# A change to a kernel

A Trainium2 kernel in raw Bass. Each change is traced through the code before it is run; then its result is given, and at the end why.

## The inputs

From the reference program:

~~~python
kernel_name = 'mk_cond_resid_d2_seqx_r4_9ea1a3'
_drawn_inputs = setup_inputs
def setup_inputs(seed: int=0):
    np.random.seed(seed)
    _w = jnp.asarray
    def _rec_inputs():
        import jax
        import jax.numpy as jnp
        _rk = jax.random.key(seed)
        x = -7.109e-05 + 0.9999 * jax.random.normal(jax.random.fold_in(_rk, 1), (8, 256, 1024), jnp.float32)
        _lenS = 256 - jax.random.randint(jax.random.fold_in(_rk, 7), (8,), 0, max(1, 256 // 4) + 1, jnp.int32)
        _lenS2 = 256 - jax.random.randint(jax.random.fold_in(_rk, 8), (8,), 0, max(1, 256 // 4) + 1, jnp.int32)
        itok_B_1_14 = jax.random.randint(jax.random.fold_in(_rk, 11), (8,), 1, 15, jnp.int32)
        itok_B_0_7 = jax.random.randint(jax.random.fold_in(_rk, 12), (8,), 0, 8, jnp.int32)
        return (x, itok_B_1_14, itok_B_0_7)
    x, itok_B_1_14, itok_B_0_7 = _rec_inputs()
    def _L0_cond_setup():
        import jax, jax.numpy as jnp
        import numpy as np
        B, S, D_IN = (8, 512, 1024)
        A, D_OUT = (16, 1024)
        key = jax.random.key(seed)
        k1, k2, k3 = jax.random.split(key, 3)
        x = jax.random.normal(k1, (B, S, D_IN), dtype=jnp.float32)
        weight = jax.random.normal(k2, (A, D_OUT, D_IN), dtype=jnp.float32) * 0.02
        adapter_ids = jax.random.randint(k3, (B,), 0, A, dtype=jnp.int64)
        return {'x': x, 'weight': weight, 'adapter_ids': adapter_ids}
    _L0_cond_all = _L0_cond_setup()
    _L0_cond_in = {k: v for k, v in _L0_cond_all.items() if k in ('weight',)}
    del _L0_cond_all
    def _L1_cond_setup():
        import jax, jax.numpy as jnp
        import numpy as np
        TOP_K = 2
        LANG_BIAS = 5.0
        SCALING = 32.0 / 16.0
        LANGUAGE_PAD_ID = -1
        key = jax.random.key(seed)
        ks = jax.random.split(key, 6)
        B, T, D, O, E, R = (4, 512, 1024, 1024, 8, 16)
        x = jax.random.normal(ks[0], (B, T, D), dtype=jnp.float32)
        language_ids = jax.random.randint(ks[1], (B,), 0, E).astype(jnp.int64)
        W = jax.random.normal(ks[2], (O, D), dtype=jnp.float32) * (1.0 / np.sqrt(D))
        Wr = jax.random.normal(ks[3], (E, D), dtype=jnp.float32) * (1.0 / np.sqrt(D))
        A = jax.random.normal(ks[4], (E, R, D), dtype=jnp.float32) * (1.0 / np.sqrt(D))
        Bm = jax.random.normal(ks[5], (O, R), dtype=jnp.float32) * 0.0
        Bm = jnp.broadcast_to(Bm, (E, O, R)) + jax.random.normal(ks[5], (E, O, R), dtype=jnp.float32) * 0.02
        return {'x': x, 'language_ids': language_ids, 'W': W, 'Wr': Wr, 'A': A, 'B': Bm}
    _L1_cond_all = _L1_cond_setup()
    _L1_cond_in = {k: v for k, v in _L1_cond_all.items() if k in ('W', 'Wr', 'A', 'B')}
    del _L1_cond_all
    return {'x': x, 'itok_B_1_14': itok_B_1_14, 'itok_B_0_7': itok_B_0_7, 'L0_cond_weight': _L0_cond_in['weight'], 'L1_cond_W': _L1_cond_in['W'], 'L1_cond_Wr': _L1_cond_in['Wr'], 'L1_cond_A': _L1_cond_in['A'], 'L1_cond_B': _L1_cond_in['B']}
def setup_inputs(seed=0):
    import zlib
    import numpy as np
    out = dict(_drawn_inputs(seed))
    spreads = {}
    factors = {'L1_cond_Wr': 2.95}
    for name, (base, spread) in spreads.items():
        noise = np.random.default_rng([zlib.crc32(name.encode()), seed]).standard_normal(out[name].shape)
        drawn = base * np.exp(spread * noise) if base else spread * noise
        out[name] = jnp.asarray(drawn.astype(out[name].dtype))
    for name, factor in factors.items():
        out[name] = (out[name] * factor).astype(out[name].dtype)
    return out
~~~

## The kernel

This version passes the check below. Parts that the changes do not touch are left out, as marked.

~~~python
from contextlib import ExitStack
import concourse.bass as bass
from concourse import mybir
F32 = mybir.dt.float32
F32R = mybir.dt.float32r
BF16 = mybir.dt.bfloat16
I32 = mybir.dt.int32
U32 = mybir.dt.uint32
ALU = mybir.AluOpType
ACT = mybir.ActivationFunctionType
P = 128
NB = 8
TOK = 256
D = 1024
K = D // P
OT = D // P
NE = 8
R = 16
ER = NE * R
NT = TOK // P
LANG_BIAS = 5.0
OUT_N = [256, 384, 384]
ROW = D + ER + NE
TURN = OUT_N[0]
AR = ER + NE
H = ROW // 2
Q = H // 2
KC = K // 2
HK = KC * P
RING = 6
XP = 4
COLD = 8
WARM = 6
ASIS = 2
STEPS = 9
B11, B21, B22, T1, T2, T3, T4 = range(7)
B12 = T4
PLAIN = 1
A11, A12, A22 = range(3)
S2, S3, S1, S4 = range(4)
A21 = S4
CD, CX, CC, CB = 0, 2, 4, 6
PRODUCTS = ["P1", "P2", "P6", "P7", "P4", "P5", "P3"]
SNAPS = ["s1", "u2", "u3", "p5"]
def diagonal(k):
    at = (ROW - TURN + k * P) if k * P < TURN else (AR + k * P - TURN)
    if at + P <= H:
        return [(0, at, 0, P)]
    if at >= H:
        return [(1, at - H, 0, P)]
    return [(0, at, 0, H - at), (1, 0, H - at, P - H + at)]
def build(nc, xT, adapter_ids, lang_ids, w_adapt, w_res, b_lora, out):
    with ExitStack() as ctx:
        def sb(name, shape, dt=F32):
            return ctx.enter_context(nc.sbuf_tensor(name, shape, dt))
# ... lines 56 to 59 left out
        def sem(name):
            return ctx.enter_context(nc.semaphore(name))
        w_at, w_hl, w_raw = [], [], []
# ... lines 63 to 72 left out
        x_hl, s_hl = sb_two("x_hl", [P, K, 2, TOK], F32R, "s_hl", [P, 4, 2, KC, P], F32R)
        x_raw = sb("x_raw", [P, K, TOK])
        y_hl = sb("y_hl", [P, 3, 2, KC, P], F32R)
        out_sb = sb("out_sb", [P, NT, ROW])
        ident = sb("ident", [P, P])
# ... lines 78 to 92 left out
        ps = ctx.enter_context(nc.psum_tensor("ps", [P, 8, 512], F32))
# ... lines 94 to 96 left out
        first_in = [sem(f"first_in{i}") for i in range(2)]
        early_in = [sem(f"early_in{i}") for i in range(2 * OT - RING)]
        w_in = [sem(f"w_in{k}") for k in range(K)]
        t_in = [sem(f"t_in{k}") for k in range(KC)]
        t4_in = [sem(f"t4_in{k}") for k in range(KC)]
        b_in = sem("b_in")
        zeros_set = sem("zeros_set")
        consts = sem("consts")
        bias_done = sem("bias_done")
        w_diag = sem("w_diag")
        t_diag = sem("t_diag")
        t4_diag = sem("t4_diag")
        w_high = sem("w_high")
        w_split = sem("w_split")
        b_high = sem("b_high")
        b_split = sem("b_split")
        t_sum = sem("t_sum")
        t4_sum = sem("t4_sum")
        t_high = [sem(f"t_high{i}") for i in range(4)]
        t_split = [sem(f"t_split{i}") for i in range(4)]
        x_high = sem("x_high")
# ... lines 118 to 120 left out
        half_done = sem("half_done")
        y_part = sem("y_part")
        y_sum = sem("y_sum")
        y_high = sem("y_high")
        y_split = sem("y_split")
        a21_high = sem("a21_high")
        a21_split = sem("a21_split")
        plain_done = sem("plain_done")
        s_sum = sem("s_sum")
        s_high = sem("s_high")
        s_split = sem("s_split")
# ... lines 132 to 144 left out
        def products_by(b, name, run):
            return (b - PLAIN) * 14 + PRODUCTS.index(name) * 2 + run + 1
        def snaps_by(b, name, run):
            return (b - PLAIN) * 8 + SNAPS.index(name) * 2 + run + 1
        def wait_evac(engine, b, piece):
            if 0 <= b < PLAIN:
                engine.wait_ge(evac_plain, b * 8 + piece + 1)
            elif b >= PLAIN:
                engine.wait_ge(evac, (b - PLAIN) * 8 + piece + 1)
        def banks(b):
            return [at + run for at in ((CC, CX, CD, CB) if b < PLAIN else (CD, CB, CC, CX)) for run in range(2)]
        def wait_bank(engine, b, bank):
            if b >= 0:
                wait_evac(engine, b, banks(b).index(bank))
        def stage1_bank(o):
            return (CD, CD + 1, CB, CB + 1)[o % 4]
        def h_bank(b, t):
            return banks(b)[4 * t]
        def result(b, piece):
            skip = AR if piece % 4 == 0 else 0
            return banks(b)[piece], slice(skip, Q), piece // 4, slice((piece % 4) * Q + skip, (piece % 4 + 1) * Q)
        def ring(b, m):
            return m if b == 0 else RING + (b - 1) * 2 * OT + m
        def half_row(b, m, tensors, early):
            if b == 0 and m >= RING:
                return early[(m - RING) // 4][:, (m - RING) % 4]
            return tensors[:, ring(b, m) % RING]
        def plain_operand(k, side):
            return ((B11, B12) if k < KC else (B21, B22))[side]
        def y_of(side, t):
            return x_raw[:, side * KC:(side + 1) * KC, t * P:(t + 1) * P]
        S_AT = {S1: (1, 1), S2: (0, 0), S3: (0, 1), S4: (1, 0)}
        block = ctx.enter_context(nc.Block())
        @block.sync
        def _(sp):
            def adapter(b):
                return sp.value_load(adapter_ids[0:1, bass.ds(b, 1)], min_val=0, max_val=w_adapt.shape[0] - 1)
            def load_x(b):
                if b - 1 < PLAIN:
                    sp.wait_ge(a21_split, b)
                else:
                    sp.wait_ge(s_split, (b - PLAIN) * 4)
                for i in range(XP):
                    ks = slice(i * K // XP, (i + 1) * K // XP)
                    sp.dma_start(x_raw[:, ks, :], xT[b, :, ks, :]).then_inc(x_in[i], 16)
            def load_a(b, a_id, m):
                g = ring(b, m)
# ... lines 192 to 201 left out
            def load_half(to, k, side, landed):
                if side == 0:
                    sp.dma_start(to, w_res[k, :, TURN:TURN + H]).then_inc(landed, 16)
                else:
                    sp.dma_start(to[:, 0:ROW - TURN - H], w_res[k, :, TURN + H:ROW]).then_inc(landed, 16)
                    sp.dma_start(to[:, ROW - TURN - H:H], w_res[k, :, 0:TURN]).then_inc(landed, 16)
            def load_w(k):
                for side in range(2):
                    load_half(w_raw[plain_operand(k, side)][:, k % KC, 1, :], k, side, w_in[k])
            def load_t(k):
                load_half(w_raw[T1][:, k, 1, :], k, 1, t_in[k])
                load_half(w_raw[T3][:, k, 1, :], k + KC, 1, t_in[k])
                load_half(w_raw[T2][:, k, 1, :], k, 0, t_in[k])
            def load_t4(k):
                sp.wait_ge(plain_done, PLAIN * 4)
                load_half(w_raw[T4][:, k, 1, :], k + KC, 0, t4_in[k])
            def load_b():
                sp.dma_start(b_raw[:, 1, 0:D - TURN], b_lora[:, TURN:D]).then_inc(b_in, 16)
                sp.dma_start(b_raw[:, 1, D - TURN:D], b_lora[:, 0:TURN]).then_inc(b_in, 16)
            def store(b, t, part):
                rows = slice(t * P, (t + 1) * P)
                if part == 0:
                    wait_evac(sp, b, 4 * t + 3)
                    sp.dma_start(out[b, rows, TURN:D], out_sb[:, t, AR:AR + D - TURN]).then_inc(stored[t], 16)
                else:
                    sp.dma_start(out[b, rows, 0:TURN], out_sb[:, t, ROW - TURN:ROW]).then_inc(stored[t], 16)
# ... lines 228 to 241 left out
            load_b()
            for m in range(RING):
                load_a(1, a_id, m)
            sp.wait_ge(half_done, 2 * OT)
            load_t(0)
            load_t(1)
            load_x(1)
            load_t(2)
            load_t(3)
            a_next = adapter(2)
            for b in range(1, NB):
                for m in range(RING, 2 * OT):
                    load_a(b, a_id, m)
                    at = m - RING
                    if at in (0, 2, 4, 6):
                        store(b - 1, at // 4, at // 2 % 2)
                    elif b == PLAIN and at // 2 < KC:
                        load_t4(at // 2)
                if b + 1 < NB:
                    a_id = a_next
                    for m in range(RING):
# ... lines 263 to 272 left out
        def _(pool):
            iota_be = out_sb[:, 1, 0:NB * NE]
            nc.gpsimd.memset(ident[:], 0.0).then_inc(consts, 1)
            pool.wait_ge(consts, 1)
            nc.gpsimd.affine_select(out=ident[:], in_=ident[:], compare_op=ALU.not_equal, fill=1.0, base=0,
                                    pattern=[[-1, P]], channel_multiplier=1).then_inc(consts, 1)
            nc.gpsimd.iota(iota8[:], pattern=[[1, NE]], base=0, channel_multiplier=0,
                           allow_small_or_imprecise_dtypes=True).then_inc(consts, 1)
            nc.gpsimd.iota(iota_be, pattern=[[0, NB], [1, NE]], base=0, channel_multiplier=0,
                           allow_small_or_imprecise_dtypes=True).then_inc(consts, 1)
            pool.wait_ge(consts, 4)
            def add_identity(op, k, side, done):
                for s, at, first, n in diagonal(k):
                    if s == side:
                        to = w_raw[op][:, k % KC, 1, at:at + n]
                        nc.gpsimd.tensor_tensor(to, to, ident[:, first:first + n], ALU.add).then_inc(done, 1)
            T_DIAG = [sum(s == 1 for j in (k, k + KC) for s, *_ in diagonal(j)) + sum(s == 0 for s, *_ in diagonal(k))
                      for k in range(KC)]
            T4_DIAG = [sum(s == 0 for s, *_ in diagonal(k + KC)) for k in range(KC)]
            def sum_t(k):
                t1, t2, t3 = (w_raw[op][:, k, 1, :] for op in (T1, T2, T3))
                pool.wait_ge(t_diag, sum(T_DIAG[:k + 1]))
                nc.gpsimd.tensor_tensor(t3, t3, t1, ALU.subtract).then_inc(t_sum, 1)
                pool.wait_ge(t_sum, 3 * k + 1)
                nc.gpsimd.tensor_tensor(t1, t1, t2, ALU.subtract).then_inc(t_sum, 1)
                pool.wait_ge(t_sum, 3 * k + 2)
                nc.gpsimd.tensor_tensor(t2, t3, t2, ALU.add).then_inc(t_sum, 1)
            def sum_t4(k):
                pool.wait_ge(t4_diag, sum(T4_DIAG[:k + 1]))
                pool.wait_ge(t_sum, 3 * k + 3)
                t4 = w_raw[T4][:, k, 1, :]
                nc.gpsimd.tensor_tensor(t4, t4, w_raw[T2][:, k, 1, :], ALU.subtract).then_inc(t4_sum, 1)
            for k in range(K):
                pool.wait_ge(w_in[k], 48)
                for side in range(2):
                    add_identity(plain_operand(k, side), k, side, w_diag)
            for k in range(KC):
                pool.wait_ge(t_in[k], 80)
                add_identity(T1, k, 1, t_diag)
                add_identity(T3, k + KC, 1, t_diag)
                add_identity(T2, k, 0, t_diag)
                sum_t(k)
            for k in range(KC):
                pool.wait_ge(t4_in[k], 16)
                add_identity(T4, k + KC, 0, t4_diag)
                sum_t4(k)
        @block.scalar
        def _(act):
            def high_x(b, i):
                act.wait_ge(x_in[i], 16 * b + 16)
                if b > 0 and b - 1 < PLAIN:
                    act.wait_ge(half_done, b * 2 * OT)
                    if i == A21:
                        act.wait_ge(plain_done, (b - 1) * 4 + 3)
                elif b > 0:
                    act.wait_ge(product, products_by(b - 1, {S2: "P6", S3: "P7", S1: "P5", S4: "P3"}[i], 1))
                ks = slice(i * K // XP, (i + 1) * K // XP)
                nc.scalar.copy(x_hl[:, ks, 0, :], x_raw[:, ks, :]).then_inc(x_high, 1)
            def high_a(b, m):
                if b == 0 and m >= RING:
                    act.wait_ge(early_in[m - RING], 16)
                else:
                    g = ring(b, m)
                    act.wait_ge(a_in[g % RING], 16 * (g // RING + (0 if g % RING == 0 else 1)))
                nc.scalar.copy(half_row(b, m, a_hl, early_hl)[:, 0, :],
                               half_row(b, m, a_raw, early_raw)[:, 1, :]).then_inc(a_high, 1)
            def high_y(b, o):
                act.wait_ge(y_sum, b * OT + o + 1)
                if o < KC:
                    nc.scalar.copy(y_hl[:, A11, 0, o, :], x_raw[:, o, 0:P]).then_inc(y_high, 1)
                else:
                    nc.scalar.copy(y_hl[:, A12:A22 + 1, 0, o - KC, :],
                                   x_raw[:, o, :].rearrange("p (t n) -> p t n", t=NT)).then_inc(y_high, 1)
            def high_w(k):
                act.wait_ge(w_in[k], 48)
                act.wait_ge(w_diag, sum(len(diagonal(j)) for j in range(k + 1)))
                for side in range(2):
                    op = plain_operand(k, side)
                    nc.scalar.copy(w_hl[op][:, k % KC, 0, :], w_raw[op][:, k % KC, 1, :]).then_inc(w_high, 1)
            def high_b():
                act.wait_ge(b_in, 32)
                nc.scalar.copy(b_hl[:, 0, :], b_raw[:, 1, :]).then_inc(b_high, 1)
            def high_t(op, k):
                if op == T4:
                    act.wait_ge(t4_sum, k + 1)
                else:
                    act.wait_ge(t_sum, 3 * k + 3)
                nc.scalar.copy(w_hl[op][:, k, 0, :], w_raw[op][:, k, 1, :]).then_inc(t_high[op - T1], 1)
            def high_a21(b):
                act.wait_ge(half_done, (b + 1) * 2 * OT)
                act.wait_ge(y_sum, (b + 1) * OT)
                nc.scalar.copy(s_hl[:, A21, 0], y_of(0, 1)).then_inc(a21_high, 1)
            def high_s(b, s):
                act.wait_ge(s_sum, (b - PLAIN) * 4 + {S1: 1, S3: 2, S2: 3, S4: 4}[s])
                nc.scalar.copy(s_hl[:, s, 0], y_of(*S_AT[s])).then_inc(s_high, 1)
            def snapshot(b, name, run):
                after, bank, t, col = {"s1": ("P1", CX, 0, 0), "u2": ("P6", CX, 0, H),
                                       "u3": ("P7", CX, 1, 0), "p5": ("P5", CB, 1, H)}[name]
                act.wait_ge(product, products_by(b, after, run))
                act.wait_ge(stored[t], 32 * b)
                col += run * Q
                nc.scalar.copy(out_sb[:, t, col:col + Q], ps[:, bank + run, 0:Q]).then_inc(snap, 1)
            def weight_of_second(b, t):
                act.wait_ge(step, STEPS * (b * NT + t) + 2)
                nc.scalar.activation(e2[:], top[:, 0:1], ACT.Exp, bias=top[:, 1:2],
                                     scale=-1.0).then_inc(exp_done, 1)
            def high_hgT(b, t):
                act.wait_ge(hgT_done, b * NT + t + 1)
                nc.scalar.copy(hgT_hl[:, t, 0, :], ps[:, h_bank(b, t), Q:Q + P]).then_inc(hgT_high, 1)
            def plain_result(b, piece):
                bank, cols, t, to = result(b, piece)
                if b > 0:
                    act.wait_ge(stored[t], 32 * b)
                act.wait_ge(lora_done, b * 8 + piece + 1)
                nc.scalar.copy(out_sb[:, t, to], ps[:, bank, cols]).then_inc(evac_plain, 1)
            def stage1(b):
                for o in range(OT):
                    if b == 0:
                        for m in (2 * o + RING + 2, 2 * o + RING + 3):
                            if m < 2 * OT:
                                high_a(b, m)
                        high_y(b, o)
                        if o >= 2:
                            high_w(o - 2)
                        continue
                    m = 2 * o + 4
                    if RING <= m < 2 * OT:
                        high_a(b, m)
                    high_y(b, o)
                    if RING <= m < 2 * OT:
                        high_a(b, m + 1)
                    if b == PLAIN:
                        high_t(T3 if o < KC else T2, o % KC)
                        if o >= KC:
                            high_t(T4, o - KC)
            def stage2_plain(b):
                high_a21(b)
                if b == 0:
                    for k in range(OT - 2, K):
                        high_w(k)
                    high_b()
                weight_of_second(b, 0)
                for m in range(RING):
                    high_a(b + 1, m)
                high_x(b + 1, 0)
                weight_of_second(b, 1)
                high_hgT(b, 0)
                for i in range(1, XP):
                    high_x(b + 1, i)
                for piece in range(4):
                    plain_result(b, piece)
                high_hgT(b, 1)
                for piece in range(4, 8):
                    plain_result(b, piece)
            def stage2(b):
                more = b + 1 < NB
                snapshot(b, "s1", 0)
# ... lines 430 to 470 left out
                high_a(0, m)
            for b in range(NB):
                stage1(b)
                if b < PLAIN:
                    stage2_plain(b)
                else:
                    stage2(b)
        @block.vector
        def _(dve):
            def low(to, raw, high):
                return nc.vector.tensor_tensor(to, raw, high.bitcast(F32), ALU.subtract)
            def low_x(b, i):
                ks = slice(i * K // XP, (i + 1) * K // XP)
                dve.wait_ge(x_high, b * XP + i + 1)
                low(x_hl[:, ks, 1, :], x_raw[:, ks, :], x_hl[:, ks, 0, :]).then_inc(x_split, 1)
            def low_a(b, m):
                dve.wait_ge(a_high, b * 2 * OT + m + 1 - ASIS)
                hl = half_row(b, m, a_hl, early_hl)
                low(hl[:, 1, :], half_row(b, m, a_raw, early_raw)[:, 1, :], hl[:, 0, :]).then_inc(a_split, 1)
# ... lines 490 to 500 left out
            def low_y(b, o):
                dve.wait_ge(y_high, b * OT + o + 1)
                if o < KC:
                    low(y_hl[:, A11, 1, o, :], x_raw[:, o, 0:P], y_hl[:, A11, 0, o, :]).then_inc(y_split, 1)
                else:
                    low(y_hl[:, A12:A22 + 1, 1, o - KC, :], x_raw[:, o, :].rearrange("p (t n) -> p t n", t=NT),
                        y_hl[:, A12:A22 + 1, 0, o - KC, :]).then_inc(y_split, 1)
            def low_w(k):
                for side in range(2):
                    op = plain_operand(k, side)
                    dve.wait_ge(w_high, 2 * k + side + 1)
                    low(w_hl[op][:, k % KC, 1, :], w_raw[op][:, k % KC, 1, :],
                        w_hl[op][:, k % KC, 0, :]).then_inc(w_split, 1)
            def low_b():
                dve.wait_ge(b_high, 1)
                low(b_hl[:, 1, :], b_raw[:, 1, :], b_hl[:, 0, :]).then_inc(b_split, 1)
            def low_t(op, k):
                dve.wait_ge(t_high[op - T1], k + 1)
                if op == T2:
                    dve.wait_ge(t4_sum, k + 1)
                low(w_hl[op][:, k, 1, :], w_raw[op][:, k, 1, :], w_hl[op][:, k, 0, :]).then_inc(t_split[op - T1], 1)
            def low_a21(b):
                dve.wait_ge(a21_high, b + 1)
                low(s_hl[:, A21, 1], y_of(0, 1), s_hl[:, A21, 0]).then_inc(a21_split, 1)
            def sums_of_y(b):
                a11, a12, a21, a22 = y_of(0, 0), y_of(1, 0), y_of(0, 1), y_of(1, 1)
                n = (b - PLAIN) * 4
                dve.wait_ge(y_split, (b + 1) * OT)
                nc.vector.tensor_tensor(a22, a21, a22, ALU.add).then_inc(s_sum, 1)
                dve.wait_ge(s_sum, n + 1)
                nc.vector.tensor_tensor(a21, a11, a21, ALU.subtract).then_inc(s_sum, 1)
                dve.wait_ge(s_sum, n + 2)
                nc.vector.tensor_tensor(a11, a22, a11, ALU.subtract).then_inc(s_sum, 1)
                dve.wait_ge(s_sum, n + 3)
                nc.vector.tensor_tensor(a12, a12, a11, ALU.subtract).then_inc(s_sum, 1)
            def low_s(b, s):
                dve.wait_ge(s_high, (b - PLAIN) * 4 + s + 1)
                low(s_hl[:, s, 1], y_of(*S_AT[s]), s_hl[:, s, 0]).then_inc(s_split, 1)
            def gates(b, t):
                base = STEPS * (b * NT + t)
                bank = h_bank(b, t)
                if b < PLAIN:
                    dve.wait_ge(plain_done, b * 4 + 1 + t)
                    h = ps[:, bank, 0:AR]
                else:
                    name, before = (("s1", "P2"), ("u3", "P4"))[t]
                    dve.wait_ge(snap, snaps_by(b, name, 0))
                    dve.wait_ge(product, products_by(b, before, 0))
                    h = out_sb[:, t, 0:AR]
                    nc.vector.tensor_tensor(h, ps[:, bank, 0:AR], h, ALU.add).then_inc(hg_sum, 1)
                    dve.wait_ge(hg_sum, (b - PLAIN) * NT + t + 1)
                nc.vector.tensor_tensor(logits[:], h[:, ER:AR], bias[:, b * NE:(b + 1) * NE],
# ... lines 553 to 579 left out
            def low_hgT(b, t):
                dve.wait_ge(hgT_high, b * NT + t + 1)
                low(hgT_hl[:, t, 1, :], ps[:, h_bank(b, t), Q:Q + P], hgT_hl[:, t, 0, :]).then_inc(hgT_split, 1)
# ... lines 583 to 597 left out
            def stage1(b):
                for o in range(OT):
                    if b == 0:
                        for m in (2 * o + RING + 2, 2 * o + RING + 3):
                            if m < 2 * OT:
                                low_a(b, m)
                    sum_y(b, o)
                    if b > 0:
                        for m in (2 * o + 4, 2 * o + 5):
                            if RING <= m < 2 * OT:
                                low_a(b, m)
                    low_y(b, o)
                    if b == 0 and o == 2:
                        language_bias()
                    if b == 0 and o >= 2:
                        low_w(o - 2)
                    if b == PLAIN:
                        low_t(T3 if o < KC else T2, o % KC)
            def stage2_plain(b):
                if b == 0:
                    for k in range(OT - 2, K):
                        low_w(k)
                low_a21(b)
                if b == 0:
                    low_b()
                gates(b, 0)
                for m in range(RING):
                    low_a(b + 1, m)
                low_x(b + 1, 0)
                gates(b, 1)
                low_hgT(b, 0)
                for i in range(1, XP):
                    low_x(b + 1, i)
                low_hgT(b, 1)
            def stage2(b):
                more = b + 1 < NB
                sums_of_y(b)
                for s in (S2, S3, S1, S4):
                    low_s(b, s)
                if b == PLAIN:
                    for k in range(KC):
                        low_t(T4, k)
                gates(b, 0)
                if b == PLAIN:
                    for k in range(KC):
                        low_t(T1, k)
                if more:
                    for m in range(4):
                        low_a(b + 1, m)
                low_hgT(b, 0)
                if more:
                    low_x(b + 1, S2)
                    low_x(b + 1, S3)
                gates(b, 1)
                if more:
                    low_a(b + 1, 4)
                    low_a(b + 1, 5)
                    low_x(b + 1, S1)
                low_hgT(b, 1)
                finish(b, 0)
                if more:
                    low_x(b + 1, S4)
                for piece in range(1, 8):
                    finish(b, piece)
# ... lines 662 to 668 left out
                low_a(0, m)
            for b in range(NB):
                stage1(b)
                if b < PLAIN:
                    stage2_plain(b)
                else:
                    stage2(b)
        @block.tensor
        def _(pe):
# ... lines 678 to 714 left out
            def plain(k, y, into, sides, start, stop):
                for i, (yy, h) in enumerate(((y[:, 0, k % KC, :], 0), (y[:, 0, k % KC, :], 1), (y[:, 1, k % KC, :], 0))):
                    for bank, side in zip(into, sides):
                        op = plain_operand(k, side)
                        for run in range(2):
                            last = nc.tensor.matmul(ps[:, bank + run, 0:Q], yy,
                                                    w_hl[op][:, k % KC, h, run * Q:(run + 1) * Q],
                                                    start=(start and i == 0), stop=(stop and i == 2))
                return last
            def turn(b, t):
                pe.wait_ge(hg_done, b * NT + t + 1)
                nc.tensor.matmul(ps[:, h_bank(b, t), Q:Q + P], out_sb[:, t, 0:ER], ident[:], start=False, stop=True,
                                 is_transpose=True, skip_group_check=True).then_inc(hgT_done, 1)
            def lora(b, t):
                pe.wait_ge(hgT_split, b * NT + t + 1)
                if b == 0:
                    pe.wait_ge(b_split, 1)
                for piece in range(4 * t, 4 * t + 4):
                    if b >= PLAIN and piece in (6, 7):
                        pe.wait_ge(snap, snaps_by(b, "u3", piece - 6))
                    bank, cols, _, to = result(b, piece)
                    at = slice(to.start - AR, to.stop - AR)
                    for i, (g, h) in enumerate(((0, 0), (0, 1), (1, 0))):
                        last = nc.tensor.matmul(ps[:, bank, cols], hgT_hl[:, t, g, :], b_hl[:, h, at],
                                                start=False, stop=(i == 2), skip_group_check=True)
                    last.then_inc(lora_done, 1)
            def stage2_plain(b):
                wait_bank(pe, b - 1, CX + 1)
                for k in range(K):
                    pe.wait_ge(y_split, b * OT + k + 1)
                    if b == 0:
                        pe.wait_ge(w_split, 2 * k + 2)
                    last = plain(k, y_hl[:, A11 if k < KC else A12], (CC, CX), (0, 1), k == 0, k == K - 1)
                last.then_inc(plain_done, 1)
                pe.wait_ge(a21_split, b + 1)
                for side, bank in ((0, CD), (1, CB)):
                    for k in range(K):
                        y = s_hl[:, A21] if k < KC else y_hl[:, A22]
                        last = plain(k, y, (bank,), (side,), k == 0, k == K - 1)
                        if side == 1 and k == 1:
                            turn(b, 0)
                        if side == 1 and k == KC - 1:
                            last.then_inc(plain_done, 1)
                        if side == 1 and k == KC:
                            lora(b, 0)
                        if side == 1 and k == K - 2:
                            turn(b, 1)
                    last.then_inc(plain_done, 1)
                lora(b, 1)
            def multiply(y, op, bank, run, start):
                for k in range(KC):
                    for i, (yl, h) in enumerate(((0, 0), (0, 1), (1, 0))):
                        last = nc.tensor.matmul(ps[:, bank + run, 0:Q], y[:, yl, k, :],
                                                w_hl[op][:, k, h, run * Q:(run + 1) * Q],
                                                start=(start and k == 0 and i == 0), stop=(k == KC - 1 and i == 2),
                                                skip_group_check=True)
                last.then_inc(product, 1)
            def stage2(b):
                n = (b - PLAIN) * 4
                pe.wait_ge(y_split, b * OT + KC)
                for run in range(2):
                    wait_bank(pe, b - 1, CX + run)
                    multiply(y_hl[:, A11], B11, CX, run, True)
                pe.wait_ge(y_split, (b + 1) * OT)
# ... lines 779 to 815 left out
                nc.tensor.matmul(ps[:, CX, :], zeros[:, 0:P], zeros, start=True, stop=True)
            for b in range(NB):
                stage1(b)
                if b < PLAIN:
                    stage2_plain(b)
                else:
                    stage2(b)
def kernel(x, itok_B_1_14, itok_B_0_7, L0_cond_weight, L1_cond_W, L1_cond_Wr, L1_cond_A, L1_cond_B):
# ... lines 824 to 830 left out
    WT = W.T
# ... lines 832 to 844 left out
    aps = [nc.dram_tensor(name, a.shape, mybir.dt.from_np(a.dtype), kind="ExternalInput").ap()
           for name, a in arrays.items()]
    out = nc.dram_tensor("out", (NB, TOK, D), F32, kind="ExternalOutput").ap()
# ... lines 848 to 851 left out
~~~

## The check

Each version is built for the chip and then run in the instruction-level simulator with its race detector on. The run must end, and the outputs must be finite and agree with the reference within bounds. A version can fail by a data race, a semaphore race, a deadlock, NaN or inf, wrong values, a read of memory that it has not written, or a refusal by the build. The simulator fills memory that was never written with NaN and refuses most reads of bytes that still belong to an earlier tile. The race detector takes semaphore waits and drains, with what follows from them, as order. Queue order serves between TensorE's matmuls and transposes, except in the row-tile case below; on another engine it does not order a compute instruction's write after an earlier compute instruction's read, whatever the distance. It also counts as data races, when nothing orders them, two engines on one PSUM bank and 32-partition quadrant, reads included; two matmuls from different row tiles of one tiling mode into one bank and quadrant; and two Pool instructions in which different Q7 cores both read or both write the same 16 partitions, the cores being counted from each operand's start partition. A wait on an engine's compute instruction covers its earlier compute instructions. Most reads of SBUF or PSUM bytes last written under another tensor's name are refused, padding included.

## Change 1, to the kernel above

~~~diff
--- before.py
+++ after.py
@@ -97,21 +97,16 @@
         first_in = [sem(f"first_in{i}") for i in range(2)]
         early_in = [sem(f"early_in{i}") for i in range(2 * OT - RING)]
         w_in = [sem(f"w_in{k}") for k in range(K)]
-        t_in = [sem(f"t_in{k}") for k in range(KC)]
-        t4_in = [sem(f"t4_in{k}") for k in range(KC)]
         b_in = sem("b_in")
         zeros_set = sem("zeros_set")
         consts = sem("consts")
         bias_done = sem("bias_done")
         w_diag = sem("w_diag")
-        t_diag = sem("t_diag")
-        t4_diag = sem("t4_diag")
         w_high = sem("w_high")
         w_split = sem("w_split")
         b_high = sem("b_high")
         b_split = sem("b_split")
-        t_sum = sem("t_sum")
-        t4_sum = sem("t4_sum")
+        t_sum = [sem(f"t_sum{i}") for i in range(4)]
         t_high = [sem(f"t_high{i}") for i in range(4)]
         t_split = [sem(f"t_split{i}") for i in range(4)]
         x_high = sem("x_high")
@@ -125,7 +120,9 @@
         y_split = sem("y_split")
         a21_high = sem("a21_high")
         a21_split = sem("a21_split")
-        plain_done = sem("plain_done")
+        b12_used = sem("b12_used")
+        a21_used = sem("a21_used")
+        h_done = sem("h_done")
         s_sum = sem("s_sum")
         s_high = sem("s_high")
         s_split = sem("s_split")
@@ -152,7 +149,7 @@
             elif b >= PLAIN:
                 engine.wait_ge(evac, (b - PLAIN) * 8 + piece + 1)
         def banks(b):
-            return [at + run for at in ((CC, CX, CD, CB) if b < PLAIN else (CD, CB, CC, CX)) for run in range(2)]
+            return [at + run for at in ((CC, CX, CB, CD) if b < PLAIN else (CD, CB, CC, CX)) for run in range(2)]
         def wait_bank(engine, b, bank):
             if b >= 0:
                 wait_evac(engine, b, banks(b).index(bank))
@@ -173,6 +170,12 @@
             return ((B11, B12) if k < KC else (B21, B22))[side]
         def y_of(side, t):
             return x_raw[:, side * KC:(side + 1) * KC, t * P:(t + 1) * P]
+        def diagonals(k):
+            return sum(len(diagonal(j)) for j in range(k + 1))
+        def splits(k):
+            return k + 1 if k < KC else 2 * (k + 1) - KC
+        def half_of(op, h):
+            return 1 - h if op == T4 else h
         S_AT = {S1: (1, 1), S2: (0, 0), S3: (0, 1), S4: (1, 0)}
         block = ctx.enter_context(nc.Block())
         @block.sync
@@ -180,8 +183,9 @@
             def adapter(b):
                 return sp.value_load(adapter_ids[0:1, bass.ds(b, 1)], min_val=0, max_val=w_adapt.shape[0] - 1)
             def load_x(b):
-                if b - 1 < PLAIN:
-                    sp.wait_ge(a21_split, b)
+                if b == 1:
+                    sp.wait_ge(a21_split, 1)
+                    sp.wait_ge(b12_used, 1)
                 else:
                     sp.wait_ge(s_split, (b - PLAIN) * 4)
                 for i in range(XP):
@@ -208,13 +212,6 @@
             def load_w(k):
                 for side in range(2):
                     load_half(w_raw[plain_operand(k, side)][:, k % KC, 1, :], k, side, w_in[k])
-            def load_t(k):
-                load_half(w_raw[T1][:, k, 1, :], k, 1, t_in[k])
-                load_half(w_raw[T3][:, k, 1, :], k + KC, 1, t_in[k])
-                load_half(w_raw[T2][:, k, 1, :], k, 0, t_in[k])
-            def load_t4(k):
-                sp.wait_ge(plain_done, PLAIN * 4)
-                load_half(w_raw[T4][:, k, 1, :], k + KC, 0, t4_in[k])
             def load_b():
                 sp.dma_start(b_raw[:, 1, 0:D - TURN], b_lora[:, TURN:D]).then_inc(b_in, 16)
                 sp.dma_start(b_raw[:, 1, D - TURN:D], b_lora[:, 0:TURN]).then_inc(b_in, 16)
@@ -242,12 +239,7 @@
             load_b()
             for m in range(RING):
                 load_a(1, a_id, m)
-            sp.wait_ge(half_done, 2 * OT)
-            load_t(0)
-            load_t(1)
             load_x(1)
-            load_t(2)
-            load_t(3)
             a_next = adapter(2)
             for b in range(1, NB):
                 for m in range(RING, 2 * OT):
@@ -255,8 +247,6 @@
                     at = m - RING
                     if at in (0, 2, 4, 6):
                         store(b - 1, at // 4, at // 2 % 2)
-                    elif b == PLAIN and at // 2 < KC:
-                        load_t4(at // 2)
                 if b + 1 < NB:
                     a_id = a_next
                     for m in range(RING):
@@ -281,49 +271,19 @@
             nc.gpsimd.iota(iota_be, pattern=[[0, NB], [1, NE]], base=0, channel_multiplier=0,
                            allow_small_or_imprecise_dtypes=True).then_inc(consts, 1)
             pool.wait_ge(consts, 4)
-            def add_identity(op, k, side, done):
-                for s, at, first, n in diagonal(k):
-                    if s == side:
-                        to = w_raw[op][:, k % KC, 1, at:at + n]
-                        nc.gpsimd.tensor_tensor(to, to, ident[:, first:first + n], ALU.add).then_inc(done, 1)
-            T_DIAG = [sum(s == 1 for j in (k, k + KC) for s, *_ in diagonal(j)) + sum(s == 0 for s, *_ in diagonal(k))
-                      for k in range(KC)]
-            T4_DIAG = [sum(s == 0 for s, *_ in diagonal(k + KC)) for k in range(KC)]
-            def sum_t(k):
-                t1, t2, t3 = (w_raw[op][:, k, 1, :] for op in (T1, T2, T3))
-                pool.wait_ge(t_diag, sum(T_DIAG[:k + 1]))
-                nc.gpsimd.tensor_tensor(t3, t3, t1, ALU.subtract).then_inc(t_sum, 1)
-                pool.wait_ge(t_sum, 3 * k + 1)
-                nc.gpsimd.tensor_tensor(t1, t1, t2, ALU.subtract).then_inc(t_sum, 1)
-                pool.wait_ge(t_sum, 3 * k + 2)
-                nc.gpsimd.tensor_tensor(t2, t3, t2, ALU.add).then_inc(t_sum, 1)
-            def sum_t4(k):
-                pool.wait_ge(t4_diag, sum(T4_DIAG[:k + 1]))
-                pool.wait_ge(t_sum, 3 * k + 3)
-                t4 = w_raw[T4][:, k, 1, :]
-                nc.gpsimd.tensor_tensor(t4, t4, w_raw[T2][:, k, 1, :], ALU.subtract).then_inc(t4_sum, 1)
             for k in range(K):
                 pool.wait_ge(w_in[k], 48)
-                for side in range(2):
-                    add_identity(plain_operand(k, side), k, side, w_diag)
-            for k in range(KC):
-                pool.wait_ge(t_in[k], 80)
-                add_identity(T1, k, 1, t_diag)
-                add_identity(T3, k + KC, 1, t_diag)
-                add_identity(T2, k, 0, t_diag)
-                sum_t(k)
-            for k in range(KC):
-                pool.wait_ge(t4_in[k], 16)
-                add_identity(T4, k + KC, 0, t4_diag)
-                sum_t4(k)
+                for side, at, first, n in diagonal(k):
+                    to = w_raw[plain_operand(k, side)][:, k % KC, 1, at:at + n]
+                    nc.gpsimd.tensor_tensor(to, to, ident[:, first:first + n], ALU.add).then_inc(w_diag, 1)
         @block.scalar
         def _(act):
             def high_x(b, i):
                 act.wait_ge(x_in[i], 16 * b + 16)
-                if b > 0 and b - 1 < PLAIN:
+                if b == 1:
                     act.wait_ge(half_done, b * 2 * OT)
                     if i == A21:
-                        act.wait_ge(plain_done, (b - 1) * 4 + 3)
+                        act.wait_ge(a21_used, 1)
                 elif b > 0:
                     act.wait_ge(product, products_by(b - 1, {S2: "P6", S3: "P7", S1: "P5", S4: "P3"}[i], 1))
                 ks = slice(i * K // XP, (i + 1) * K // XP)
@@ -345,19 +305,20 @@
                                    x_raw[:, o, :].rearrange("p (t n) -> p t n", t=NT)).then_inc(y_high, 1)
             def high_w(k):
                 act.wait_ge(w_in[k], 48)
-                act.wait_ge(w_diag, sum(len(diagonal(j)) for j in range(k + 1)))
-                for side in range(2):
-                    op = plain_operand(k, side)
+                act.wait_ge(w_diag, diagonals(k))
+                for op in ((B11,) if k < KC else (B21, B22)):
                     nc.scalar.copy(w_hl[op][:, k % KC, 0, :], w_raw[op][:, k % KC, 1, :]).then_inc(w_high, 1)
             def high_b():
                 act.wait_ge(b_in, 32)
                 nc.scalar.copy(b_hl[:, 0, :], b_raw[:, 1, :]).then_inc(b_high, 1)
             def high_t(op, k):
+                act.wait_ge(t_sum[op - T1], k + 1)
                 if op == T4:
-                    act.wait_ge(t4_sum, k + 1)
-                else:
-                    act.wait_ge(t_sum, 3 * k + 3)
-                nc.scalar.copy(w_hl[op][:, k, 0, :], w_raw[op][:, k, 1, :]).then_inc(t_high[op - T1], 1)
+                    act.wait_ge(b12_used, 1)
+                    act.wait_ge(t_sum[T1 - T1], k + 1)
+                    act.wait_ge(t_sum[T3 - T1], k + 1)
+                nc.scalar.copy(w_hl[op][:, k, half_of(op, 0), :],
+                               w_raw[op][:, k, half_of(op, 1), :]).then_inc(t_high[op - T1], 1)
             def high_a21(b):
                 act.wait_ge(half_done, (b + 1) * 2 * OT)
                 act.wait_ge(y_sum, (b + 1) * OT)
@@ -405,25 +366,24 @@
                         high_t(T3 if o < KC else T2, o % KC)
                         if o >= KC:
                             high_t(T4, o - KC)
-            def stage2_plain(b):
-                high_a21(b)
-                if b == 0:
-                    for k in range(OT - 2, K):
-                        high_w(k)
-                    high_b()
-                weight_of_second(b, 0)
+            def stage2_first():
+                high_a21(0)
+                for k in range(OT - 2, K):
+                    high_w(k)
+                high_b()
+                for i in range(XP - 1):
+                    high_x(1, i)
                 for m in range(RING):
-                    high_a(b + 1, m)
-                high_x(b + 1, 0)
-                weight_of_second(b, 1)
-                high_hgT(b, 0)
-                for i in range(1, XP):
-                    high_x(b + 1, i)
-                for piece in range(4):
-                    plain_result(b, piece)
-                high_hgT(b, 1)
-                for piece in range(4, 8):
-                    plain_result(b, piece)
+                    high_a(1, m)
+                high_x(1, XP - 1)
+                weight_of_second(0, 0)
+                high_hgT(0, 0)
+                weight_of_second(0, 1)
+                for piece in range(2):
+                    plain_result(0, piece)
+                high_hgT(0, 1)
+                for piece in range(2, 8):
+                    plain_result(0, piece)
             def stage2(b):
                 more = b + 1 < NB
                 snapshot(b, "s1", 0)
@@ -471,8 +431,8 @@
                 high_a(0, m)
             for b in range(NB):
                 stage1(b)
-                if b < PLAIN:
-                    stage2_plain(b)
+                if b == 0:
+                    stage2_first()
                 else:
                     stage2(b)
         @block.vector
@@ -506,19 +466,43 @@
                     low(y_hl[:, A12:A22 + 1, 1, o - KC, :], x_raw[:, o, :].rearrange("p (t n) -> p t n", t=NT),
                         y_hl[:, A12:A22 + 1, 0, o - KC, :]).then_inc(y_split, 1)
             def low_w(k):
-                for side in range(2):
-                    op = plain_operand(k, side)
-                    dve.wait_ge(w_high, 2 * k + side + 1)
+                for op in ((B11,) if k < KC else (B21, B22)):
+                    dve.wait_ge(w_high, splits(k) - (op == B21))
+                    if op == B11:
+                        dve.wait_ge(t_sum[T1 - T1], k + 1)
+                    elif op == B21:
+                        dve.wait_ge(t_sum[T4 - T1], k - KC + 1)
+                    else:
+                        dve.wait_ge(t_sum[T2 - T1], k - KC + 1)
+                        dve.wait_ge(t_sum[T3 - T1], k - KC + 1)
                     low(w_hl[op][:, k % KC, 1, :], w_raw[op][:, k % KC, 1, :],
                         w_hl[op][:, k % KC, 0, :]).then_inc(w_split, 1)
+            def sum_t1(k):
+                dve.wait_ge(half_done, RING + min(k + 2, 4))
+                dve.wait_ge(w_diag, diagonals(k))
+                nc.vector.tensor_tensor(w_raw[T1][:, k, 1, :], w_raw[B12][:, k, 1, :], w_raw[B11][:, k, 1, :],
+                                        ALU.subtract).then_inc(t_sum[T1 - T1], 1)
+            def sums_t(k):
+                dve.wait_ge(half_done, 2 * OT)
+                dve.wait_ge(w_diag, diagonals(k + KC))
+                b12, b21, b22, t1, t2, t3 = (w_raw[op][:, k, 1, :] for op in (B12, B21, B22, T1, T2, T3))
+                nc.vector.tensor_tensor(t3, b22, b12, ALU.subtract).then_inc(t_sum[T3 - T1], 1)
+                dve.wait_ge(t_sum[T1 - T1], k + 1)
+                nc.vector.tensor_tensor(t2, b22, t1, ALU.subtract).then_inc(t_sum[T2 - T1], 1)
+                dve.wait_ge(t_sum[T2 - T1], k + 1)
+                nc.vector.tensor_tensor(w_raw[T4][:, k, half_of(T4, 1), :], b21, t2,
+                                        ALU.subtract).then_inc(t_sum[T4 - T1], 1)
             def low_b():
                 dve.wait_ge(b_high, 1)
                 low(b_hl[:, 1, :], b_raw[:, 1, :], b_hl[:, 0, :]).then_inc(b_split, 1)
             def low_t(op, k):
                 dve.wait_ge(t_high[op - T1], k + 1)
+                if op == T1:
+                    dve.wait_ge(t_sum[T2 - T1], k + 1)
                 if op == T2:
-                    dve.wait_ge(t4_sum, k + 1)
-                low(w_hl[op][:, k, 1, :], w_raw[op][:, k, 1, :], w_hl[op][:, k, 0, :]).then_inc(t_split[op - T1], 1)
+                    dve.wait_ge(t_sum[T4 - T1], k + 1)
+                low(w_hl[op][:, k, half_of(op, 1), :], w_raw[op][:, k, half_of(op, 1), :],
+                    w_hl[op][:, k, half_of(op, 0), :]).then_inc(t_split[op - T1], 1)
             def low_a21(b):
                 dve.wait_ge(a21_high, b + 1)
                 low(s_hl[:, A21, 1], y_of(0, 1), s_hl[:, A21, 0]).then_inc(a21_split, 1)
@@ -540,7 +524,7 @@
                 base = STEPS * (b * NT + t)
                 bank = h_bank(b, t)
                 if b < PLAIN:
-                    dve.wait_ge(plain_done, b * 4 + 1 + t)
+                    dve.wait_ge(h_done, t + 1)
                     h = ps[:, bank, 0:AR]
                 else:
                     name, before = (("s1", "P2"), ("u3", "P4"))[t]
@@ -609,26 +593,31 @@
                     low_y(b, o)
                     if b == 0 and o == 2:
                         language_bias()
-                    if b == 0 and o >= 2:
-                        low_w(o - 2)
+                    if b == 0 and o >= KC - 1 and o < 2 * KC - 1:
+                        sum_t1(o - KC + 1)
+                        low_w(o - KC + 1)
                     if b == PLAIN:
                         low_t(T3 if o < KC else T2, o % KC)
-            def stage2_plain(b):
-                if b == 0:
-                    for k in range(OT - 2, K):
-                        low_w(k)
-                low_a21(b)
-                if b == 0:
-                    low_b()
-                gates(b, 0)
-                for m in range(RING):
-                    low_a(b + 1, m)
-                low_x(b + 1, 0)
-                gates(b, 1)
-                low_hgT(b, 0)
-                for i in range(1, XP):
-                    low_x(b + 1, i)
-                low_hgT(b, 1)
+            def stage2_first():
+                sums_t(0)
+                low_w(KC)
+                low_a21(0)
+                for k in range(1, KC):
+                    sums_t(k)
+                    low_w(k + KC)
+                low_b()
+                for i in range(XP - 1):
+                    low_x(1, i)
+                gates(0, 0)
+                low_a(1, 0)
+                low_a(1, 1)
+                low_hgT(0, 0)
+                gates(0, 1)
+                low_x(1, XP - 1)
+                low_a(1, 2)
+                low_hgT(0, 1)
+                for m in range(3, RING):
+                    low_a(1, m)
             def stage2(b):
                 more = b + 1 < NB
                 sums_of_y(b)
@@ -669,8 +658,8 @@
                 low_a(0, m)
             for b in range(NB):
                 stage1(b)
-                if b < PLAIN:
-                    stage2_plain(b)
+                if b == 0:
+                    stage2_first()
                 else:
                     stage2(b)
         @block.tensor
@@ -738,34 +727,44 @@
                         last = nc.tensor.matmul(ps[:, bank, cols], hgT_hl[:, t, g, :], b_hl[:, h, at],
                                                 start=False, stop=(i == 2), skip_group_check=True)
                     last.then_inc(lora_done, 1)
-            def stage2_plain(b):
-                wait_bank(pe, b - 1, CX + 1)
-                for k in range(K):
-                    pe.wait_ge(y_split, b * OT + k + 1)
-                    if b == 0:
-                        pe.wait_ge(w_split, 2 * k + 2)
-                    last = plain(k, y_hl[:, A11 if k < KC else A12], (CC, CX), (0, 1), k == 0, k == K - 1)
-                last.then_inc(plain_done, 1)
-                pe.wait_ge(a21_split, b + 1)
-                for side, bank in ((0, CD), (1, CB)):
-                    for k in range(K):
-                        y = s_hl[:, A21] if k < KC else y_hl[:, A22]
-                        last = plain(k, y, (bank,), (side,), k == 0, k == K - 1)
-                        if side == 1 and k == 1:
-                            turn(b, 0)
-                        if side == 1 and k == KC - 1:
-                            last.then_inc(plain_done, 1)
-                        if side == 1 and k == KC:
-                            lora(b, 0)
-                        if side == 1 and k == K - 2:
-                            turn(b, 1)
-                    last.then_inc(plain_done, 1)
-                lora(b, 1)
+            def stage2_first():
+                pe.wait_ge(y_sum, OT - 2)
+                for k in range(KC):
+                    pe.wait_ge(y_split, k + 1)
+                    pe.wait_ge(w_split, splits(k))
+                    plain(k, y_hl[:, A11], (CC,), (0,), k == 0, False)
+                    for t, bank in ((0, CX), (1, CD)):
+                        for run in range(2):
+                            last = nc.tensor.matmul(ps[:, bank + run, 0:Q], x_raw[:, k, t * P:(t + 1) * P],
+                                                    w_raw[B12][:, k, 1, run * Q:(run + 1) * Q],
+                                                    start=(k == 0), stop=False)
+                last.then_inc(b12_used, 1)
+                pe.wait_ge(a21_split, 1)
+                pe.wait_ge(y_sum, OT)
+                for k in range(KC):
+                    last = plain(k, s_hl[:, A21], (CB,), (0,), k == 0, False)
+                last.then_inc(a21_used, 1)
+                for k in range(KC, K):
+                    pe.wait_ge(y_split, k + 1)
+                    pe.wait_ge(w_split, splits(k))
+                    last = plain(k, y_hl[:, A12], (CC, CX), (0, 1), False, k == K - 1)
+                last.then_inc(h_done, 1)
+                for k in range(KC, K):
+                    last = plain(k, y_hl[:, A22], (CB,), (0,), False, k == K - 1)
+                last.then_inc(h_done, 1)
+                for k in range(KC, K):
+                    plain(k, y_hl[:, A22], (CD,), (1,), False, k == K - 1)
+                    if k == KC:
+                        turn(0, 0)
+                    elif k == K - 2:
+                        lora(0, 0)
+                        turn(0, 1)
+                lora(0, 1)
             def multiply(y, op, bank, run, start):
                 for k in range(KC):
                     for i, (yl, h) in enumerate(((0, 0), (0, 1), (1, 0))):
                         last = nc.tensor.matmul(ps[:, bank + run, 0:Q], y[:, yl, k, :],
-                                                w_hl[op][:, k, h, run * Q:(run + 1) * Q],
+                                                w_hl[op][:, k, half_of(op, h), run * Q:(run + 1) * Q],
                                                 start=(start and k == 0 and i == 0), stop=(k == KC - 1 and i == 2),
                                                 skip_group_check=True)
                 last.then_inc(product, 1)
@@ -816,8 +815,8 @@
                 nc.tensor.matmul(ps[:, CX, :], zeros[:, 0:P], zeros, start=True, stop=True)
             for b in range(NB):
                 stage1(b)
-                if b < PLAIN:
-                    stage2_plain(b)
+                if b == 0:
+                    stage2_first()
                 else:
                     stage2(b)
 def kernel(x, itok_B_1_14, itok_B_0_7, L0_cond_weight, L1_cond_W, L1_cond_Wr, L1_cond_A, L1_cond_B):
~~~

### Trace

1. The diff, in order.
   - Semaphores: `t_in`, `t4_in`, `t_diag`, `t4_diag`, `t4_sum` and `plain_done` go. `t_sum` becomes four. `b12_used`, `a21_used`, `h_done` are new.
   - `banks(0)` becomes CC, CX, CB, CD. Helpers `diagonals`, `splits` and `half_of` are new.
   - SP: `load_x(1)` waits `a21_split` and `b12_used`; `load_t` and `load_t4` go.
   - Pool: of its work on the weights, only the identity additions remain.
   - ACT: `high_x`, `high_w`, `high_t` and `stage2_first` change.
   - DVE: `low_w`, `sum_t1`, `sums_t`, `low_t`, the `gates` wait, and the order in stage 1 and `stage2_first` change.
   - PE: `stage2_first` multiplies fp32 `x_raw` by `w_raw[B12]`; `multiply` uses `half_of`.

2. Algebra of the T operands. The old Pool code gave T3 = B22-B12, T1 = B12-B11, T2 = T3+B11, T4 = B21-T2. The new code gives t3 = b22-b12, t1 = b12-b11, t2 = b22-t1 = b22-b12+b11, T4 = b21-t2. The formulas are equal. The identity is already in the B operands, since `sum_t1(k)` waits `diagonals(k)` and `sums_t(k)` waits `diagonals(k + KC)`. Diagonal starts are 904, 1032, 136, 264, 392, 520, 648, 776 with H = 580; only k=5 splits, for 9 pieces. Every k has a piece issued after `w_in[k]` reaches 48, so `w_diag` also carries the DMA.

3. Does T4 overwrite B12 while it is read? T4 and B12 are both index 6. `half_of(T4, 1)` is 0, so `sums_t` writes half 0, while raw B12 stays in half 1. `high_w` and `low_w` no longer touch B12, so half 0 is free. `high_t(T4,k)` writes half 1 after `b12_used` (PE reads), `t_sum[0] >= k+1` (T1's read) and `t_sum[2] >= k+1` (T3's read). It reads half 0 after `t_sum[3] >= k+1`. `low_t(T4)` waits `t_high[3]` and rewrites half 0. `multiply` takes high from half 1 and low from half 0. Names agree: raw reads follow raw writes, and PE then reads `w_hl`. All readers are covered.

4. Do the in-place low parts destroy inputs of the sums? `low_w` for B11 waits `t_sum[0] >= k+1`. For B21, k=4, it waits `w_high >= splits(4)-1 = 5` and `t_sum[3] >= 1`; for B22, `w_high >= 6`, `t_sum[1] >= 1`, `t_sum[2] >= 1`. At k=7 the waits are 11 and 12, and `w_split` ends at 4+8 = 12 = `splits(7)`. `low_t(T1)` waits for T2's read and `low_t(T2)` for T4's. The DVE read-after-write pairs T1 to T2 and T2 to T4 have waits too, as the Trainium skill's page "VectorE: DVE Perf Modes" demands, because DRAIN does not make them safe. T3 is next read through `t_sum[2]`.

5. T1 over the early half rows. The allocation lines are left out, so the placement of `early` is not visible. If `early[0]` slot k is T1's slot k, row m = 6+k must be done, that is `half_done >= 7+k`. The code waits 8, 9, 10, 10 for k = 0..3, which covers 7, 8, 9, 10. T2 and T3 are written only after 16. If `early[0]` lay elsewhere the T1 waits might be short; no printed line shows that.

6. DVE stage 1 of batch 0: o=3..6 run `sum_t1(0..3)` and `low_w(0..3)`. ACT issued `high_w(k)` at o=k+2, one trip earlier. By o=3 the early half rows through m=15 are handled by both engines, so PE can reach `half_done` 10 without a later DVE trip. No cycle appears.

7. PE's new fp32 reads. `x_raw[:,k]` for k<4 holds summed y in both token halves; `y_sum >= 6` covers it. `w_raw[B12]` is covered by `w_split >= k+1`, posted after DVE waited `diagonals(k)`. The operands are both F32 with 128 partitions, N = 290, output inside one 2 KiB bank. They accumulate fp32 alongside the fp32r products.

8. PSUM occupancy. `stage1_bank` gives o=4..7 banks 4, 5, 6, 7. `y_sum >= 6` frees CD = 4, 5 while DVE may still read 6, 7; CB is written only after `y_sum >= 8`. CC and CX were written by the earlier version after only `y_split >= 1`, and `stage1_bank` never names them. The body of `sum_y` is left out.

9. Start flags and products. CC starts in `plain` at k=0; CX and CD start on both runs at k=0 in the fp32 matmul; CB starts at k=0. Later products use False. Result t0 is CC = A11·B11+A12·B21 and CX = A11·B12+A12·B22; t1 is CB = A21·B11+A22·B21 and CD = A21·B12+A22·B22. That matches pieces 0..7 in `banks(0)`. `turn` writes columns 290 to 417 of CC or CB, whose bits the start cleared, since the Trainium skill's PSUM page gives the whole bank as the zero region.

10. Bank sharing near the gates. `gates(0,0)` reads CC after `h_done` 1, when PE has left CC until `turn`, which waits `hg_done`. `gates(0,1)` reads CB after `h_done` 2; PE then works in CD, CC and CX. `lora` waits `hgT_split`, after both the ACT and DVE reads of hgT. `plain_result` trails `lora_done` piece by piece, and each piece is its own bank. Stage 1 of batch 1 on CD now maps to pieces 6, 7 through `banks(0).index`.

11. `load_x(1)` overwrites `x_raw`. Earlier readers: ACT's `high_y` and `high_a21` (followed by DVE waits), DVE's `low_y` and `low_a21` (through `a21_split`), and PE (through `b12_used`). `x_hl` quarter i is 1024 elements, the same as `s_hl[:, i]`. Quarters 0..2 wait `half_done` 16; quarter 3 waits `a21_used`, whose inc follows PE's last A21 read, and PE had waited `a21_split`. The second pass over `y_hl` does not use `s_hl`.

12. Could the new order hang? ACT passes `high_x(1,3)` once PE posts `a21_used`, which needs `a21_split` and `w_split` 4, both earlier on DVE. DVE waits in `low_x(1,0..2)` on SP, whose `b12_used` needs only `w_split` 4, `y_split` 4 and `y_sum` 6. `gates(0,0)` needs `h_done` 1, hence `w_split` 12, posted before `low_b`. Its exp comes from ACT after `high_x(1,3)`. `high_hgT(0,0)` needs `turn(0,0)`, then `low_hgT(0,0)` releases `lora(0,0)` at k=6, while DVE goes on to `gates(0,1)` with `h_done` 2 already posted. `turn(0,1)` follows; ACT's pieces 0 and 1 need only `lora_done` 2, posted before it. `high_hgT(0,1)`, `low_hgT(0,1)` and `lora(0,1)` then complete. The `a_high` and `x_high` counts keep their per-semaphore order.

13. Batch 1: stage 1 calls `high_t(T3/T2/T4)` with sums complete in batch 0. The T1 high part is in left-out lines of `stage2`, but its helper waits `t_sum[0]`. Each `t_sum`, `t_high`, `t_split` semaphore has one incrementing engine, so no mixed-source count arises.

14. Weighing. No fault is found. The riskiest new access is `high_t(T4)` overwriting raw B12 in half 1, closed by `act.wait_ge(b12_used, 1)` with the T1 and T3 waits. The remaining doubt is the unseen placement of `early` and the builder's view of mixed fp32 and fp32r groups. The forecast is that the version should pass.

Verdict before the run: it passes the check (chance of passing: 82 in 100).

### Result

The version passed the check. It also gave the right result on a Trainium2 chip.

## Why change 1 passed

A near version failed with a data race:

~~~text
PsumBankConflict: PSUM bank conflict (core 0): PE WRITE(ps) and the earlier DVE READ(ps) both use PSUM bank 0, partitions 0-31, and nothing orders them: the earlier instruction is DVE instruction #32 and engine PE is only synchronized with DVE instructions through #31.
Prior Instruction I-1996 : DVE TensorTensor wait:S[half_done]>=10 out=[dt.float32@x_raw_set+1024:[[2048, 128], [1, 256]]] in=[dt.float32@ps_set:[[4096, 128], [1, 256]], dt.float32@x_raw_set+1024:[[2048, 128], [1, 256]]] op=AluOpType.add  update:S[y_sum]++1
[cut]
~~~

From that version to this one:

~~~diff
--- before.py
+++ after.py
@@ -729,4 +729,5 @@
                     last.then_inc(lora_done, 1)
             def stage2_first():
+                pe.wait_ge(y_sum, OT - 2)
                 for k in range(KC):
                     pe.wait_ge(y_split, k + 1)
~~~

The easiest place to break is PE's early write into CD, banks 0 and 1. Stage 1 uses `stage1_bank(o)`, so o=4 and o=5 lie in those banks, and DVE's `sum_y` reads them. The new `stage2_first` writes `CD` at k=0, through the `(1, CD)` entry of its loop.

Without the added line, PE's k=0 waits are `y_split` 1 and `w_split` 1. DVE posts `w_split` 1 in trip o=3, after `sum_t1(0)`, and its next instruction is the o=4 sum. The message shows this: DVE #32 waits `half_done>=10`, reads bank 0 and writes `x_raw_set+1024`, which is k=4, while PE is ordered only through #31.

`pe.wait_ge(y_sum, OT - 2)` waits for six sums, so the reads at o=4 and o=5 are done. The reads at o=6 and o=7 are in CB, banks 6 and 7, and `pe.wait_ge(y_sum, OT)` stands before CB's first product.

The rule is that two engines on one bank and quadrant must be ordered. It comes from the message and the stated check. The Trainium skill's PSUM page calls such overlap a hardware error on trn2. The near version on a chip: not run.

Before the change, CD's first product came after `a21_split`, which follows `high_a21`'s wait for all `y_sum` counts.

The trace in hindsight. The forecast was right. Step 8 decided it: it named CD, the DVE reads and the `y_sum >= 6` wait. Two of its statements are false. "o=4..7 banks 4, 5, 6, 7" and "CD = 4, 5": `CD, CX, CC, CB = 0, 2, 4, 6`, so the banks are 0, 1, 6, 7 and CD is 0, 1. "after only `y_split >= 1`": the earlier version also waited `w_split` 2 at k=0.

Step 14 ranked the T4 overwrite as riskiest, not the CD write. Step 5 on `early` and the unseen `sum_y` rested on left-out lines. The result settles for this build the doubt about `early` and about mixing fp32 with fp32r products in one group.

To carry over. When a matmul is moved earlier into a PSUM bank that a previous stage also used, compute the bank numbers and find the wait that covers the last reader of each, because a wait on another of that engine's counters may stop one instruction short.
